# Reworked softmax shift computation in the attention stage: scaled source score, three shift steps per graph instead of four, renumbered semaphore waits

A Trainium2 kernel in raw Bass, reviewed for correctness before it was run.

## The reference

~~~python
import numpy as np
import jax
import jax.numpy as jnp
def _softmax(x, axis=-1):
    return jax.nn.softmax(x, axis=axis)
def _gelu(x):
    return jax.nn.gelu(x, approximate=True)
def _silu(x):
    return jax.nn.silu(x)
def _sigmoid(x):
    return jax.nn.sigmoid(x)
def _layernorm(x, axis=-1, eps=1e-05):
    m = jnp.mean(x, axis=axis, keepdims=True)
    v = jnp.var(x, axis=axis, keepdims=True)
    return (x - m) / jnp.sqrt(v + eps)
def _scatter_add(tgt, idx, src, axis=0):
    return tgt.at[idx].add(src)
def _segment_sum(src, seg, n):
    return jax.ops.segment_sum(src, seg, n)
kernel_name = 'mk_adj_ffn_d1_adj_r2_af7ca8'
def setup_inputs(seed: int=0):
    np.random.seed(seed)
    _w = jnp.asarray
    def _rec_inputs():
        import jax
        import jax.numpy as jnp
        _gk = jax.random.key(seed)
        x = 7.22e-05 + 1 * jax.random.normal(jax.random.fold_in(_gk, 1), (16, 512, 128), jnp.float32)
        _w = (1.0 + jnp.arange(512, dtype=jnp.float32)) ** (-0.5)
        _w = _w / _w.mean()
        _pij = jnp.clip(0.00390625 * _w[:, None] * _w[None, :], 0.0, 1.0)
        _a = jax.random.uniform(jax.random.fold_in(_gk, 2), (16, 512, 512)) < _pij
        adj = _a.astype(jnp.int32)
        return (x, adj)
    x, adj = _rec_inputs()
    def _L0_gnn_setup():
        import jax, jax.numpy as jnp
        import numpy as np
        B, N, IN_F, OUT_F = (32, 512, 128, 128)
        ALPHA = 0.2
        NEG_INF = -9000000000000000.0
        key = jax.random.key(seed)
        k1, k2, k3, k4 = jax.random.split(key, 4)
        h = jax.random.normal(k1, (B, N, IN_F), dtype=jnp.float32)
        adj = jax.random.randint(k2, (B, N, N), 0, 2, dtype=jnp.int32)
        W = jax.random.normal(k3, (OUT_F, IN_F), dtype=jnp.float32) * 0.05
        a = jax.random.normal(k4, (1, 2 * OUT_F), dtype=jnp.float32) * 0.05
        return {'h': h, 'adj': adj, 'W': W, 'a': a}
    _L0_gnn_all = _L0_gnn_setup()
    _L0_gnn_in = {k: v for k, v in _L0_gnn_all.items() if k in ('W', 'a')}
    del _L0_gnn_all
    def _L0_ffn_setup():
        import math
        import jax, jax.numpy as jnp
        import numpy as np
        CAPACITY_FACTOR = 1.25
        TOP_K = 2
        LN_EPS = 1e-05
        def _layer_norm(x, gamma, beta):
            mu = jnp.mean(x, axis=-1, keepdims=True)
            var = jnp.var(x, axis=-1, keepdims=True)
            return (x - mu) * jax.lax.rsqrt(var + LN_EPS) * gamma + beta
        key = jax.random.key(seed)
        ks = jax.random.split(key, 4)
        B, S, D, F, E = (8, 2048, 128, 256, 8)
        x = jax.random.normal(ks[0], (B, S, D), dtype=jnp.float32)
        Wr = jax.random.normal(ks[1], (D, E), dtype=jnp.float32) / np.sqrt(D)
        br = jnp.zeros((E,), jnp.float32)
        W1 = jax.random.normal(ks[2], (E, D, F), dtype=jnp.float32) / np.sqrt(D)
        b1 = jnp.zeros((E, F), jnp.float32)
        W2 = jax.random.normal(ks[3], (E, F, D), dtype=jnp.float32) / np.sqrt(F)
        b2 = jnp.zeros((E, D), jnp.float32)
        gamma = jnp.ones((D,), jnp.float32)
        beta = jnp.zeros((D,), jnp.float32)
        return {'x': x, 'Wr': Wr, 'br': br, 'W1': W1, 'b1': b1, 'W2': W2, 'b2': b2, 'gamma': gamma, 'beta': beta}
    _L0_ffn_all = _L0_ffn_setup()
    _L0_ffn_in = {k: v for k, v in _L0_ffn_all.items() if k in ('Wr', 'br', 'W1', 'b1', 'W2', 'b2', 'gamma', 'beta')}
    del _L0_ffn_all
    return {'x': x, 'adj': adj, 'L0_gnn_W': _L0_gnn_in['W'], 'L0_gnn_a': _L0_gnn_in['a'], 'L0_ffn_Wr': _L0_ffn_in['Wr'], 'L0_ffn_br': _L0_ffn_in['br'], 'L0_ffn_W1': _L0_ffn_in['W1'], 'L0_ffn_b1': _L0_ffn_in['b1'], 'L0_ffn_W2': _L0_ffn_in['W2'], 'L0_ffn_b2': _L0_ffn_in['b2'], 'L0_ffn_gamma': _L0_ffn_in['gamma'], 'L0_ffn_beta': _L0_ffn_in['beta']}
def reference(x, adj, L0_gnn_W, L0_gnn_a, L0_ffn_Wr, L0_ffn_br, L0_ffn_W1, L0_ffn_b1, L0_ffn_W2, L0_ffn_b2, L0_ffn_gamma, L0_ffn_beta):
    import jax
    import jax.numpy as jnp
    def _L0_gnn_ref(h, adj, W, a):
        import jax, jax.numpy as jnp
        import numpy as np
        B, N, IN_F, OUT_F = (32, 512, 128, 128)
        ALPHA = 0.2
        NEG_INF = -9000000000000000.0
        Wh = jnp.einsum('bni,oi->bno', h, W)
        a1 = a[0, :OUT_F]
        a2 = a[0, OUT_F:]
        si = Wh @ a1
        sj = Wh @ a2
        e = jax.nn.leaky_relu(si[:, :, None] + sj[:, None, :], negative_slope=ALPHA)
        attention = jnp.where(adj > 0, e, NEG_INF)
        attention = jax.nn.softmax(attention, axis=-1)
        h_prime = jnp.einsum('bij,bjo->bio', attention, Wh)
        return jax.nn.elu(h_prime)
    def _L0_ffn_ref(x, Wr, br, W1, b1, W2, b2, gamma, beta):
        import math
        import jax, jax.numpy as jnp
        import numpy as np
        CAPACITY_FACTOR = 1.25
        TOP_K = 2
        LN_EPS = 1e-05
        def _layer_norm(x, gamma, beta):
            mu = jnp.mean(x, axis=-1, keepdims=True)
            var = jnp.var(x, axis=-1, keepdims=True)
            return (x - mu) * jax.lax.rsqrt(var + LN_EPS) * gamma + beta
        B, S, D = x.shape
        E = Wr.shape[1]
        N = B * S
        K = TOP_K
        logits = jnp.mean(x, axis=1) @ Wr + br
        routing_weights = jax.nn.softmax(logits, axis=-1)
        capacity = float(math.ceil(N * CAPACITY_FACTOR / E))
        expected_loads = routing_weights.sum(axis=0) * (N / B)
        scale = jnp.where(expected_loads > capacity, capacity / expected_loads, 1.0)
        routing_weights = jax.nn.softmax(routing_weights * scale, axis=-1)
        rw_tok = jnp.broadcast_to(routing_weights[:, None, :], (B, S, E)).reshape(N, E)
        top_w, top_i = jax.lax.top_k(rw_tok, K)
        top_w = jax.nn.softmax(top_w, axis=-1)
        xf = x.reshape(N, D)
        h = jax.nn.gelu(jnp.einsum('nd,edf->enf', xf, W1) + b1[:, None, :], approximate=False)
        y = jnp.einsum('enf,efd->end', h, W2) + b2[:, None, :]
        w_dense = jnp.zeros((N, E), x.dtype).at[jnp.arange(N)[:, None], top_i].add(top_w)
        out = jnp.einsum('ne,end->nd', w_dense, y).reshape(B, S, D)
        out = _layer_norm(out + x, gamma, beta)
        return out
    x = x + _L0_gnn_ref(_layernorm(x, axis=-1), adj, L0_gnn_W, L0_gnn_a)
    x = x + _L0_ffn_ref(_layernorm(x, axis=-1), L0_ffn_Wr, L0_ffn_br, L0_ffn_W1, L0_ffn_b1, L0_ffn_W2, L0_ffn_b2, L0_ffn_gamma, L0_ffn_beta)
    return x
_drawn_inputs = setup_inputs
def setup_inputs(seed=0):
    import zlib
    import numpy as np
    out = dict(_drawn_inputs(seed))
    spreads = {'L0_ffn_br': (0.0, 0.1),
     'L0_ffn_b1': (0.0, 0.381),
     'L0_ffn_b2': (0.0, 0.28),
     'L0_ffn_gamma': (1.0, 0.2),
     'L0_ffn_beta': (0.0, 0.1)}
    factors = {}
    for name, (base, spread) in spreads.items():
        noise = np.random.default_rng([zlib.crc32(name.encode()), seed]).standard_normal(out[name].shape)
        drawn = base * np.exp(spread * noise) if base else spread * noise
        out[name] = jnp.asarray(drawn.astype(out[name].dtype))
    for name, factor in factors.items():
        out[name] = (out[name] * factor).astype(out[name].dtype)
    return out
~~~

## The kernel before

This version passed the check below.

Parts that the change does not touch are left out, as marked.

~~~python
from contextlib import ExitStack
import concourse.bass as bass
from concourse import mybir
F32 = mybir.dt.float32
F32R = mybir.dt.float32r
BF16 = mybir.dt.bfloat16
I32 = mybir.dt.int32
U32 = mybir.dt.uint32
ALU = mybir.AluOpType
ACT = mybir.ActivationFunctionType
AX_X = mybir.AxisListType.X
P = 128
MASKED = float(2**53)
ALPHA = 0.2
LN_EPS = 1e-5
CAPACITY_FACTOR = 1.25
TOP_K = 2
def gat_moe_kernel(nc, x, adj, gnn_w, gnn_a, w_router, b_router, w1, b1, w2, b2, gamma, beta, out):
    B, N, D = x.shape
    E, _, F = w1.shape
    T = N // P
    FC = F // P
    KC = TOP_K * FC
    WHX = D + 3
    BANK = 512
# ... lines 26 to 30 left out
    with ExitStack() as ctx:
        def sb(name, shape, dt=F32):
            return ctx.enter_context(nc.sbuf_tensor(name, shape, dt))
        def psum(name, shape, dt=F32):
            return ctx.enter_context(nc.psum_tensor(name, shape, dt))
        def sem(name):
            return ctx.enter_context(nc.semaphore(name))
# ... lines 38 to 42 left out
        ones = sb("ones", [P, P])
        idle_in = sb("idle_in", [P, N], BF16)
        minus_half = sb("minus_half", [P, T])
        gnn_w_sb = sb("gnn_w_sb", [P, D])
        a_src = sb("a_src", [P, 1])
        a_dst = sb("a_dst", [P, 1])
        w_stats = sb("w_stats", [P, 6])
        w_mean = sb("w_mean", [P, 2])
        gnn_w_centred = sb("gnn_w_centred", [P, D])
        wh_weights = sb("wh_weights", [P, D + 2])
        beta_less_one = sb("beta_less_one", [P, D])
        gamma_bc = sb("gamma_bc", [P, D])
        mask = sb("mask", [P, T, N], BF16)
        xnt = sb("xnt", [P, N])
        whx = [sb(f"whx{i}", [P, T, WHX]) for i in range(3)]
        masked_even = sb("masked_even", [P, T, N])
        leaky = sb("leaky", [P, T, N])
        logit = sb("logit", [P, T, N])
        prob_t = sb("prob_t", [P, T, N])
        dst_max = sb("dst_max", [P, T])
        z_max = sb("z_max", [P, T])
        row_max = sb("row_max", [P, T])
        shift_pos = [sb(f"shift_pos{i}", [P, T]) for i in range(2)]
        shift_neg = sb("shift_neg", [P, T])
        inv_sum = sb("inv_sum", [P, T])
        bn12 = [sb(f"bn12_{i}", [P, 2, T, 3]) for i in range(2)]
        var12 = sb("var12", [P, 2, T])
        rstd12 = [sb(f"rstd12_{i}", [P, 2, T]) for i in range(4)]
        bn2 = sb("bn2", [P, T, 6])
        mv2 = sb("mv2", [P, T, 2])
        veps2 = sb("veps2", [P, T])
        nm2 = sb("nm2", [P, T])
        rstd2 = sb("rstd2", [P, T])
        nb2 = [sb(f"nb2_{i}", [P, T]) for i in range(2)]
        bn3 = sb("bn3", [P, T, 6])
        mv3 = [sb(f"mv3_{i}", [P, T, 2]) for i in range(2)]
        veps3 = sb("veps3", [P, T])
        nm3 = sb("nm3", [P, T])
        rstd3 = [sb(f"rstd3_{i}", [P, T]) for i in range(2)]
        nb3 = [sb(f"nb3_{i}", [P, T]) for i in range(2)]
        wr_sb = sb("wr_sb", [P, E])
        br_sb = sb("br_sb", [B, E])
        b1_sb = sb("b1_sb", [E, F])
# ... lines 86 to 107 left out
        b2_spread = nc.dram_tensor("b2_spread", [B, D], F32, kind="Internal")
# ... lines 109 to 111 left out
        with ExitStack() as attention:
            def early(name, shape, dt=F32):
                return attention.enter_context(nc.sbuf_tensor(name, shape, dt))
# ... lines 115 to 129 left out
        tr_ps = banks[:, 0, :]
        dst_ps = banks[:, 1, :]
        wh_ps = banks[:, 2:4, :].rearrange("p b (u n) -> p (b u) n", u=2)
        lt_ps = [banks[:, 4, :], banks[:, 5, :]]
# ... lines 134 to 147 left out
        s_dconst = sem("vector_constants")
        s_centre = sem("gnn_weights_centred")
        s_prep_ps = sem("gnn_weights_in_psum")
        s_prep = sem("gnn_weights_ready")
        s_bn1 = sem("bn1_stats")
# ... lines 153 to 218 left out
        END = B - 2
        NORM_LAG = 5
        PAIRS = T // 2
        WARM = (11, 3, 2, 7)
# ... lines 223 to 225 left out
        def _(sp):
# ... lines 227 to 237 left out
            sp.dma_start(gnn_w_sb[:], gnn_w).then_inc(s_gw, 16)
            sp.dma_start(a_src[:], gnn_a[0:1, 0:D].rearrange("a d -> d a")).then_inc(s_gw, 16)
            sp.dma_start(a_dst[:], gnn_a[0:1, D:2 * D].rearrange("a d -> d a")).then_inc(s_gw, 16)
            load_x(0)
# ... lines 242 to 289 left out
        def _(pool):
# ... lines 291 to 295 left out
            nc.gpsimd.iota(expert_iota[:], pattern=[[1, E]], base=0, channel_multiplier=0,
                           allow_small_or_imprecise_dtypes=True).then_inc(s_const, 1)
            pool.wait_ge(s_const, 3)
            def load_adj(b):
# ... lines 300 to 302 left out
            def norms(b):
# ... lines 304 to 319 left out
                nc.gpsimd.tensor_scalar(var12[:, kinds, :], bn[:, kinds, :, 2], 1.0 / D, LN_EPS, ALU.mult,
                                        ALU.add).then_inc(s_norm, 1)
                if second:
                    nc.gpsimd.tensor_scalar(nm2[:], bn[:, 1, :, 1], -1.0, 0.0, ALU.mult, ALU.add).then_inc(s_n2, 1)
                pool.wait_ge(s_norm, 2 * b + 1)
                nc.gpsimd.tensor_tensor(rstd[:, kinds, :], var12[:, kinds, :],
                                        minus_half[:].unsqueeze(1).to_broadcast([P, 2, T])[:, kinds, :],
                                        ALU.pow).then_inc(s_norm, 1)
                if second:
                    pool.wait_ge(s_norm, 2 * b + 2)
                    pool.wait_ge(s_n2, 2 * c + 1)
                    nc.gpsimd.tensor_tensor(nb2[b % 2][:], nm2[:], rstd[:, 1, :], ALU.mult).then_inc(s_n2, 1)
            def scale_x2(b):
                c = b + NORM_LAG
# ... lines 334 to 336 left out
                for t in range(T):
                    tile = slice(t * D, (t + 1) * D)
                    nc.gpsimd.tensor_scalar(x_all[:, b, tile], x1_all[:, b, tile], rstd12[c % 4][:, 1, t:t + 1],
                                            nb2[c % 2][:, t:t + 1], ALU.mult, ALU.add).then_inc(s_x2, 1)
            def norm2_last_pair(i):
                pair = slice(2 * i, 2 * i + 2)
                pool.wait_ge(s_mv2, 2 * i + 2)
                nc.gpsimd.tensor_scalar(veps2[:, pair], mv2[:, pair, 1], LN_EPS, 1.0, ALU.add, ALU.mult).then_inc(s_n2e, 1)
                pool.wait_ge(s_n2e, 1 + 2 * i)
                nc.gpsimd.tensor_tensor(rstd2[:, pair], veps2[:, pair], minus_half[:, pair], ALU.pow).then_inc(s_n2e, 1)
# ... lines 347 to 365 left out
            pool.wait_ge(s_gb, 32)
            nc.gpsimd.tensor_scalar(beta_less_one[:], beta_less_one[:], -1.0, 1.0, ALU.add, ALU.mult).then_inc(s_const, 1)
            pool.wait_ge(s_const, 4)
            pool.wait_ge(s_idx, 1)
# ... lines 370 to 381 left out
            def norm3(b):
# ... lines 383 to 388 left out
                pool.wait_ge(s_mv3, T * b + T)
                nc.gpsimd.tensor_scalar(veps3[:], mv3[par][:, :, 1], LN_EPS, 1.0, ALU.add, ALU.mult).then_inc(s_pch3, 1)
                nc.gpsimd.tensor_scalar(nm3[:], mv3[par][:, :, 0], -1.0, 0.0, ALU.mult, ALU.add).then_inc(s_pch3, 1)
                pool.wait_ge(s_pch3, base + 2)
                nc.gpsimd.tensor_tensor(rstd3[par][:], veps3[:], minus_half[:], ALU.pow).then_inc(s_pch3, 1)
                pool.wait_ge(s_pch3, base + 3)
                nc.gpsimd.tensor_tensor(nb3[par][:], nm3[:], rstd3[par][:], ALU.mult).then_inc(s_pch3, 1)
            def step2(n):
                if 0 <= n <= B - 1:
                    norm3(n)
                if n == 0:
                    load_b2(2)
            for n in range(B - 1):
                step2(n)
            b, par = B - 1, (B - 1) % 2
            pool.wait_ge(s_pch3, 4 * (B - 1))
            pool.wait_ge(s_zn, T * (b - 1))
            for t in range(T):
                pool.wait_ge(s_mv3_last, t + 1)
                nc.gpsimd.tensor_scalar(veps3[:, t:t + 1], mv3[par][:, t, 1:2], LN_EPS, 1.0, ALU.add,
                                        ALU.mult).then_inc(s_pow_last, 1)
                pool.wait_ge(s_pow_last, 2 * t + 1)
                nc.gpsimd.tensor_tensor(rstd3[par][:, t:t + 1], veps3[:, t:t + 1], minus_half[:, t:t + 1],
                                        ALU.pow).then_inc(s_pow_last, 1)
        @block.vector
        def _(dve):
            nc.vector.memset(idle_in[:], 1.0).then_inc(s_dconst, 1)
            nc.vector.memset(ones[:], 1.0).then_inc(s_dconst, 1)
            for i in range(3):
                nc.vector.memset(whx[i][:], 1.0).then_inc(s_dconst, 1)
            dve.wait_ge(s_gw, 48)
            nc.vector.bn_stats(w_stats[:], gnn_w_sb[:]).then_inc(s_centre, 1)
            dve.wait_ge(s_centre, 1)
            nc.vector.bn_aggr(w_mean[:], w_stats[:]).then_inc(s_centre, 1)
            dve.wait_ge(s_centre, 2)
            nc.vector.tensor_scalar(gnn_w_centred[:], gnn_w_sb[:], w_mean[:, 0:1], None, ALU.subtract).then_inc(s_centre, 1)
            def stats1(b):
                dve.wait_ge(s_x[b % 4], 16 * (b // 4) + 16)
                if b >= 2:
                    dve.wait_ge(s_norm, 2 * (b - 1))
                for t in range(0, T, 2):
                    nc.vector.bn_stats(bn12[b % 2][:, 0, t:t + 2, :].rearrange("p t k -> p (t k)"),
                                       x_all[:, b, t * D:(t + 2) * D].rearrange("p (t d) -> p d t", t=2)).then_inc(s_bn1, 1)
            def make_mask(b):
                dve.wait_ge(s_adj[b % 2], 16 * (b // 2) + 16)
                nc.vector.tensor_scalar(mask[:], adj_sb[b % 2][:], 0.0, -MASKED, ALU.is_le, ALU.mult).then_inc(s_mask, 1)
            def masked_max(b, t):
                if t == 0:
                    dve.wait_ge(s_mask, b + 1)
                    dve.wait_ge(s_dst, b + 1)
                nc.vector.tensor_tensor_reduce(out=masked_dst[b % 2][:, t, :], in0=mask[:, t, :], in1=dst_ps, scale=1.0,
                                               scalar=-3e38, op0=ALU.add, op1=ALU.max,
                                               accum_out=dst_max[:, t:t + 1]).then_inc(s_md, 1)
            def shift_max(b):
                dve.wait_ge(s_md, T * b + T)
                nc.vector.tensor_tensor(z_max[:], whx[b % 3][:, :, 1], dst_max[:], ALU.add).then_inc(s_shift, 1)
            def shift_row(b):
                dve.wait_ge(s_shift, 4 * b + 1)
                nc.vector.scalar_tensor_tensor(out=row_max[:], in0=z_max[:], scalar=ALPHA, in1=z_max[:], op0=ALU.mult,
                                               op1=ALU.max).then_inc(s_shift, 1)
            def shift_low(b):
                dve.wait_ge(s_shift, 4 * b + 2)
                if b >= 1:
                    dve.wait_ge(s_leaky, T * b)
                nc.vector.scalar_tensor_tensor(out=shift_neg[:], in0=whx[b % 3][:, :, 1], scalar=ALPHA, in1=row_max[:],
                                               op0=ALU.mult, op1=ALU.subtract).then_inc(s_shift, 1)
            def shift_high(b):
                dve.wait_ge(s_shift, 4 * b + 2)
                nc.vector.tensor_tensor(shift_pos[b % 2][:], whx[b % 3][:, :, 1], row_max[:], ALU.subtract).then_inc(s_shift, 1)
            def logits(b, t):
                if t == 0:
                    dve.wait_ge(s_shift, 4 * b + 4)
                dve.wait_ge(s_leaky, T * b + t + 1)
                if b >= 1:
                    dve.wait_ge(s_lt, T * (b - 1) + t + 1)
                nc.vector.scalar_tensor_tensor(out=logit[:, t, :], in0=masked_dst[b % 2][:, t, :],
                                               scalar=shift_pos[b % 2][:, t:t + 1], in1=leaky[:, t, :],
                                               op0=ALU.add, op1=ALU.max).then_inc(s_logit, 1)
            def invert_sums(b):
                if b >= 1:
                    dve.wait_ge(s_hatt, T * b)
                dve.wait_ge(s_av, T * b + T)
                nc.vector.reciprocal(inv_sum[:], av_ps[:, :, D]).then_inc(s_inv, 1)
            def residual_pos(b):
                dve.wait_ge(s_hatt, T * b + T)
                nc.vector.scalar_tensor_tensor(out=x1_part[:], in0=h_att[:].rearrange("p t d -> p (t d)"), scalar=0.0,
                                               in1=x_all[:, b, :], op0=ALU.max, op1=ALU.add).then_inc(s_x1p, 1)
            def residual_neg(b):
                dve.wait_ge(s_hexp, b + 1)
                dve.wait_ge(s_x1p, b + 1)
                nc.vector.scalar_tensor_tensor(out=x1_all[:, b, :], in0=h_exp[:], scalar=1.0, in1=x1_part[:],
                                               op0=ALU.min, op1=ALU.add).then_inc(s_x1, 1)
            def stats2(b):
                dve.wait_ge(s_x1, b + 1)
# ... lines 483 to 485 left out
                    nc.vector.bn_stats(bn12[(b + NORM_LAG) % 2][:, 1, t:t + 2, :].rearrange("p t k -> p (t k)"),
                                       x1_all[:, b, t * D:(t + 2) * D].rearrange("p (t d) -> p d t", t=2)).then_inc(s_bn2, 1)
            def scale_x2_last(t):
                tile = slice(t * D, (t + 1) * D)
                dve.wait_ge(s_n2e, 2 + 2 * (t // 2))
                nc.vector.tensor_scalar(x_all[:, B - 1, tile], x1_all[:, B - 1, tile], mv2[:, t, 0:1], rstd2[:, t:t + 1],
                                        ALU.subtract, ALU.mult).then_inc(s_x2e, 1)
            def split_w1_lo(part):
                es = slice(part * E // 4, (part + 1) * E // 4)
                dve.wait_ge(s_w1hi, part + 1)
                nc.vector.tensor_tensor(w1_parts[:, es, 1, :], w1_parts[:, es, 1, :].bitcast(F32),
                                        w1_parts[:, es, 0, :].bitcast(F32), ALU.subtract).then_inc(s_w1lo, 1)
            def step(n):
                if 0 <= n - 2 <= END:
                    residual_neg(n - 2)
                if 0 <= n + 4 <= B - 1:
                    stats1(n + 4)
                if 0 <= n <= B - 1:
                    shift_low(n)
                if 0 <= n - 2 <= END:
                    stats2(n - 2)
                if 0 <= n <= B - 1:
                    shift_high(n)
                if 0 <= n + 1 <= B - 1:
                    masked_max(n + 1, 0)
                if 0 <= n <= B - 1:
                    logits(n, 0)
                if 0 <= n <= B - 1:
                    logits(n, 1)
                if 0 <= n - 1 <= END:
                    invert_sums(n - 1)
                if 0 <= n + 1 <= B - 1:
                    masked_max(n + 1, 1)
                if 0 <= n <= B - 1:
                    logits(n, 2)
                if 0 <= n + 1 <= B - 1:
                    masked_max(n + 1, 2)
                if 0 <= n <= B - 1:
                    logits(n, 3)
                if 0 <= n + 1 <= B - 1:
                    masked_max(n + 1, 3)
                if 0 <= n - 1 <= END:
                    residual_pos(n - 1)
                if 0 <= n + 1 <= B - 1:
                    shift_max(n + 1)
                if 0 <= n + 2 <= B - 1:
                    make_mask(n + 2)
                if 0 <= n + 1 <= B - 1:
                    shift_row(n + 1)
            stats1(0)
            stats1(1)
            make_mask(0)
            for t in range(T):
                masked_max(0, t)
            shift_max(0)
            shift_row(0)
            shift_low(0)
            shift_high(0)
            stats1(2)
            make_mask(1)
            logits(0, 0)
            masked_max(1, 0)
            logits(0, 1)
            masked_max(1, 1)
            logits(0, 2)
            masked_max(1, 2)
            logits(0, 3)
            masked_max(1, 3)
            shift_max(1)
            stats1(3)
            shift_row(1)
            shift_low(1)
            shift_high(1)
            make_mask(2)
            stats1(4)
            stats1(5)
            masked_max(2, 0)
            logits(1, 0)
            logits(1, 1)
            invert_sums(0)
            masked_max(2, 1)
            logits(1, 2)
            masked_max(2, 2)
            logits(1, 3)
            masked_max(2, 3)
            residual_pos(0)
            shift_max(2)
            make_mask(3)
            shift_row(2)
            for n in range(2, B - 1):
                step(n)
            residual_neg(END - 1)
            shift_low(B - 1)
            stats2(END - 1)
            shift_high(B - 1)
            logits(B - 1, 0)
            logits(B - 1, 1)
            invert_sums(END)
            logits(B - 1, 2)
            logits(B - 1, 3)
            split_w1_lo(0)
            residual_pos(END)
            def split_x2t_lo(b):
                par = b % 2
                if b >= 2:
                    dve.wait_ge(s_hid_ps, KC * (b - 1))
                dve.wait_ge(s_hi, b + 1)
                nc.vector.tensor_tensor(x2t_lo[par][:], x2t_all[:, b, :], x2t_hi[par][:].bitcast(F32),
                                        ALU.subtract).then_inc(s_x2lo, 1)
            def invert_tile(t):
                b = B - 1
                if t == 0:
                    dve.wait_ge(s_hatt, T * b)
                dve.wait_ge(s_av, T * b + t + 1)
                nc.vector.reciprocal(inv_sum[:, t:t + 1], last_av_ps[t][:, D:D + 1]).then_inc(s_inv, 1)
            def residual_pos_tile(t):
                b, tile = B - 1, slice(t * D, (t + 1) * D)
                dve.wait_ge(s_hatt, T * b + t + 1)
                nc.vector.scalar_tensor_tensor(out=x1_part[:, tile], in0=h_att[:, t, :], scalar=0.0,
                                               in1=x_all[:, b, tile], op0=ALU.max, op1=ALU.add).then_inc(s_x1p, 1)
            def residual_neg_tile(t):
                b, tile = B - 1, slice(t * D, (t + 1) * D)
                dve.wait_ge(s_hexp, b + t + 1)
                dve.wait_ge(s_x1p, b + t + 1)
                nc.vector.scalar_tensor_tensor(out=x1_all[:, b, tile], in0=h_exp[:, tile], scalar=1.0,
                                               in1=x1_part[:, tile], op0=ALU.min, op1=ALU.add).then_inc(s_x1, 1)
            def stats_tile(t):
                b, tile = B - 1, slice(t * D, (t + 1) * D)
# ... lines 614 to 649 left out
            def row_softmax(src, dst, s, n_act):
                link(nc.vector.reduce_max(s[:, 0:1], src, AX_X))
                link(nc.vector.tensor_scalar(s[:, 1:2], s[:, 0:1], -1.0, None, ALU.mult))
                dve.wait_ge(s_ract, n_act)
                link(nc.vector.reciprocal(s[:, 3:4], s[:, 2:3]))
                link(nc.vector.tensor_scalar(dst, r_exp[:], s[:, 3:4], None, ALU.mult))
            dve.wait_ge(s_rw, 64)
            dve.wait_ge(s_rps, 1)
# ... lines 658 to 660 left out
            link(nc.vector.scalar_tensor_tensor(out=r_logit[:], in0=r_ps[0:B, 0:E], scalar=1.0 / N, in1=br_sb[:],
                                                op0=ALU.mult, op1=ALU.add))
            link(nc.vector.reduce_max(r_s1[:, 0:1], r_logit[:], AX_X))
            link(nc.vector.tensor_scalar(r_s1[:, 1:2], r_s1[:, 0:1], -1.0, None, ALU.mult))
            router_steps["shifted"] = rc[0]
            split_x2t_lo(0)
            dve.wait_ge(s_ract, 1)
            link(nc.vector.reciprocal(r_s1[:, 3:4], r_s1[:, 2:3]))
            link(nc.vector.tensor_scalar(r_weight[:], r_exp[:], r_s1[:, 3:4], None, ALU.mult))
            router_steps["weighted"] = rc[0]
            split_w1_lo(3)
# ... lines 672 to 711 left out
            def add_b2(b):
# ... lines 713 to 715 left out
                nc.vector.tensor_tensor(x_all[:, b, :].rearrange("p (t d) -> p t d", t=T),
                                        x_all[:, b, :].rearrange("p (t d) -> p t d", t=T),
                                        b2_mix[:, b, :].unsqueeze(1).to_broadcast([P, T, D]), ALU.add).then_inc(s_x2b, 1)
            def add_beta(b):
                par = b % 2
                nc.vector.tensor_tensor(x1_all[:, b, :].rearrange("p (t d) -> p t d", t=T),
                                        x1_all[:, b, :].rearrange("p (t d) -> p t d", t=T),
                                        beta_less_one[:].unsqueeze(1).to_broadcast([P, T, D]), ALU.add).then_inc(s_x1b, 1)
            def sum_z(b):
                par = b % 2
                dve.wait_ge(s_y, b + 1)
                dve.wait_ge(s_x2b, b + 1)
                if b >= 2:
                    dve.wait_ge(s_zn, T * (b - 1))
                nc.vector.tensor_tensor(zs[par], y_ps[par], x_all[:, b, :], ALU.add).then_inc(s_z, 1)
            def stats3(b):
                par = b % 2
# ... lines 733 to 744 left out
            def scale_gamma(b):
# ... lines 746 to 749 left out
                nc.vector.tensor_tensor(zg.rearrange("p (t d) -> p t d", t=T), zn[par].rearrange("p (t d) -> p t d", t=T),
                                        gamma_bc[:].unsqueeze(1).to_broadcast([P, T, D]), ALU.mult).then_inc(s_zg, 1)
            def finish(b):
                par = b % 2
# ... lines 754 to 756 left out
                dve.wait_ge(s_x1b, b + 1)
                nc.vector.tensor_tensor(out_sb[par], zg, x1_all[:, b, :], ALU.add).then_inc(s_o, 1)
            dve.wait_ge(s_gb, 32)
            dve.wait_ge(s_x2, T * END)
# ... lines 761 to 788 left out
            def gamma_tile(t):
                par, tile = 1, slice(t * D, (t + 1) * D)
                nc.vector.scalar_tensor_tensor(out=zn[par][:, tile], in0=last_y_ps[t], scalar=mv3[par][:, t, 0:1],
                                               in1=gamma_bc[:], op0=ALU.subtract, op1=ALU.mult).then_inc(s_zg_last, 1)
            def out_tile(t):
                b, par, tile = B - 1, 1, slice(t * D, (t + 1) * D)
# ... lines 795 to 799 left out
                nc.vector.scalar_tensor_tensor(out=out_sb[par][:, tile], in0=zn[par][:, tile],
                                               scalar=rstd3[par][:, t:t + 1], in1=x1_all[:, b, tile], op0=ALU.mult,
                                               op1=ALU.add).then_inc(s_o_last, 1)
            def last_stats(t):
                b, par = B - 1, (B - 1) % 2
# ... lines 805 to 826 left out
            dve.wait_ge(s_mv3_last, 3)
            gamma_tile(2)
            last_stats(3)
            out_tile(1)
            dve.wait_ge(s_mv3_last, 4)
            gamma_tile(3)
            out_tile(2)
            out_tile(3)
        @block.scalar
        def _(act):
            def copy_xnt(b):
                act.wait_ge(s_xt_ps, b + 1)
                if b >= 1:
                    act.wait_ge(s_wh_ps, b)
                nc.scalar.copy(xnt[:], tr_ps).then_inc(s_xt, 1)
            def copy_wh(b):
                act.wait_ge(s_wh_ps, b + 1)
                if b < 3:
                    act.wait_ge(s_dconst, 5)
                else:
                    act.wait_ge(s_av, T * (b - 2))
                    act.wait_ge(s_shift, 4 * (b - 2))
                act.wait_ge(s_norm, 2 * b + 2)
                for t in range(T):
                    nc.scalar.activation(whx[b % 3][:, t, 0:D + 2], wh_ps[:, t, 0:D + 2], ACT.Copy,
                                         scale=rstd12[b % 4][:, 0, t:t + 1]).then_inc(s_wh, 1)
            def leaky_part(b, t):
                if t == 0:
                    act.wait_ge(s_shift, 4 * b + 3)
                if b >= 1:
                    act.wait_ge(s_logit, T * (b - 1) + t + 1)
                nc.scalar.activation(leaky[:, t, :], masked_dst[b % 2][:, t, :], ACT.Identity,
                                     bias=shift_neg[:, t:t + 1], scale=ALPHA).then_inc(s_leaky, 1)
            def normalize(b):
                act.wait_ge(s_inv, b + 1)
                if b >= 1:
                    act.wait_ge(s_hexp, b)
                    act.wait_ge(s_x1p, b)
                for t in range(T):
                    nc.scalar.activation(h_att[:, t, :], av_ps[:, t, 0:D], ACT.Copy,
                                         scale=inv_sum[:, t:t + 1]).then_inc(s_hatt, 1)
            def exp_h(b):
                act.wait_ge(s_hatt, T * b + T)
                if b >= 1:
                    act.wait_ge(s_x1, b)
                nc.scalar.activation(h_exp[:], h_att[:].rearrange("p t d -> p (t d)"), ACT.Exp).then_inc(s_hexp, 1)
            def last_normalize(t):
                b = B - 1
                if t == 0:
                    act.wait_ge(s_hexp, b)
# ... lines 877 to 935 left out
            copy_xnt(0)
            act.wait_ge(s_prep_ps, 1)
            nc.scalar.copy(wh_weights[:], dst_ps[:, 0:D + 2]).then_inc(s_prep, 1)
            copy_wh(0)
            copy_xnt(1)
# ... lines 941 to 1036 left out
        def _(pe):
            def keep_busy(times, unread=lt_ps[0]):
                for _ in range(times):
                    nc.tensor.matmul(unread, idle_in[:, 0:P], idle_in[:], start=True, stop=True)
            def transpose_x(b):
                if b >= 5:
# ... lines 1043 to 1046 left out
                for t in range(T):
                    last = nc.tensor.transpose(tr_ps[:, t * P:(t + 1) * P], x_all[:, b, t * D:(t + 1) * D], ident[:])
                last.then_inc(s_xt_ps, 1)
            def project(b):
# ... lines 1051 to 1053 left out
                for t in range(T):
                    last = nc.tensor.matmul(wh_ps[:, t, 0:D + 2], xnt[:, t * P:(t + 1) * P], wh_weights[:],
                                            start=True, stop=True)
                last.then_inc(s_wh_ps, 1)
            def spread_dst(b):
# ... lines 1059 to 1061 left out
                for t in range(T):
                    last = nc.tensor.transpose(dst_ps[:, t * P:(t + 1) * P], whx[b % 3][:, t, 0:1].to_broadcast([P, P]),
                                               ident[:])
                last.then_inc(s_dst, 1)
            def transpose_x2(b):
# ... lines 1067 to 1070 left out
                else:
                    pe.wait_ge(s_x2, T * b + T)
                pe.wait_ge(s_xt, min(b + 5, B))
                if b >= 1:
                    pe.wait_ge(s_x2t, b)
                for t in range(T):
                    last = nc.tensor.transpose(tr_ps[:, t * P:(t + 1) * P], x_all[:, b, t * D:(t + 1) * D], ident[:])
                last.then_inc(s_x2t_ps, 1)
            def transpose_logits(b, t):
# ... lines 1080 to 1082 left out
                for c in range(T):
                    last = nc.tensor.transpose(lt_ps[t % 2][:, c * P:(c + 1) * P], logit[:, t, c * P:(c + 1) * P],
                                               ident[:])
                last.then_inc(s_lt, 1)
            def attend(b, t):
# ... lines 1088 to 1095 left out
                for c in range(T):
                    last = nc.tensor.matmul(into[:, 0:D + 1], prob_t[:, t, c * P:(c + 1) * P],
                                            whx[b % 3][:, c, 2:WHX], start=(c == 0), stop=(c == T - 1))
                last.then_inc(s_av, 1)
            def step(n):
# ... lines 1101 to 1109 left out
                    transpose_logits(n, 1)
                if 0 <= n + 2 <= B - 1:
                    project(n + 2)
                if 0 <= n <= B - 1:
                    transpose_logits(n, 2)
                if 0 <= n <= B - 1:
                    attend(n, 0)
                if 0 <= n <= B - 1:
                    transpose_logits(n, 3)
                if 0 <= n <= B - 1:
                    attend(n, 1)
                if 0 <= n + 2 <= B - 1:
                    spread_dst(n + 2)
                if 0 <= n <= B - 1:
                    attend(n, 2)
            pe.wait_ge(s_dconst, 1)
            keep_busy(8)
            pe.wait_ge(s_dconst, 2)
            pe.wait_ge(s_const, 1)
            transpose_x(0)
            pe.wait_ge(s_gw, 48)
            pe.wait_ge(s_centre, 3)
            nc.tensor.transpose(dst_ps[:, 2:D + 2], gnn_w_centred[:], ident[:])
            nc.tensor.matmul(dst_ps[:, 0:1], gnn_w_centred[:], a_dst[:], start=True, stop=True)
            nc.tensor.matmul(dst_ps[:, 1:2], gnn_w_centred[:], a_src[:], start=True, stop=True).then_inc(s_prep_ps, 1)
            pe.wait_ge(s_prep, 1)
            project(0)
            keep_busy(5)
            spread_dst(0)
            transpose_x(1)
            keep_busy(2)
            project(1)
            keep_busy(5)
            spread_dst(1)
            transpose_x(2)
            keep_busy(5)
            transpose_logits(0, 0)
            keep_busy(3, lt_ps[1])
            project(2)
            transpose_logits(0, 1)
            transpose_logits(0, 2)
            attend(0, 0)
            transpose_logits(0, 3)
            attend(0, 1)
            spread_dst(2)
            attend(0, 2)
# ... lines 1156 to 1167 left out
            def stay_warm(times):
                for _ in range(times):
                    nc.tensor.matmul(lt_ps[0], mask[:, 0, 0:P], mask[:, 1, :], start=True, stop=True)
            transpose_x2(B - 3)
            stay_warm(WARM[0])
# ... lines 1173 to 1175 left out
            for t in range(T):
                pe.wait_ge(s_x2e, t + 1)
                last = nc.tensor.matmul(r_ps[:, 64:65], x_all[:, B - 1, t * D:(t + 1) * D], ones[:, 0:1],
                                        start=(t == 0), stop=(t == T - 1))
            last.then_inc(s_rps, 1)
            pe.wait_ge(s_rw, 64)
            pe.wait_ge(s_x2t, B - 1)
            pe.wait_ge(s_rdve, router_steps["summed"])
            nc.tensor.matmul(r_ps[0:B, 0:E], x2_sum[:], wr_sb[:], start=True, stop=True).then_inc(s_rps, 1)
            transpose_x2(B - 1)
            stay_warm(WARM[2])
            pe.wait_ge(s_rdve, router_steps["weighted"])
            nc.tensor.matmul(r2_ps[0:B, 0:E], ones[0:B, 0:B], r_weight[:], start=True, stop=True).then_inc(s_rps, 1)
            stay_warm(WARM[3])
            pe.wait_ge(s_rdve, router_steps["onehot"])
            for k in range(TOP_K):
                last = nc.tensor.transpose(r_ps[0:E, 16 * k:16 * k + B], onehot[:, k, :], ident[0:B, 0:B])
            last.then_inc(s_rps, 1)
            def select_b1():
                pe.wait_ge(s_rdve, router_steps["transposed"])
                oh = onehot_t[:].rearrange("e b k -> e (b k)")
                for c in range(FC):
                    last = nc.tensor.matmul(r2_ps[:, 64 + c * B * TOP_K:64 + (c + 1) * B * TOP_K],
                                            b1_sb[:, c * P:(c + 1) * P], oh, start=True, stop=True)
                last.then_inc(s_rps, 1)
            def spread_gates():
                pe.wait_ge(s_rdve, router_steps["gated"])
                nc.tensor.matmul(r_ps[:, 64:64 + B * TOP_K], ones[0:B, :], w_diag[:].rearrange("b c k -> b (c k)"),
                                 start=True, stop=True).then_inc(s_rps, 1)
            def mix_b2():
                pe.wait_ge(s_rdve, router_steps["dense"])
                nc.tensor.matmul(r2_ps[0:B, 128:128 + D], w_dense_t[:], b2_sb[:], start=True, stop=True).then_inc(s_rps, 1)
            def hidden_part(b, between=(None,) * KC):
                par = b % 2
                first = b == 0
# ... lines 1211 to 1213 left out
                for kc in range(KC):
# ... lines 1215 to 1220 left out
                    hi, lo = w1_pair[b % 3][:, k, 0, columns], w1_pair[b % 3][:, k, 1, columns]
                    nc.tensor.matmul(hid_ps[kc], lo, x2t_hi[par][:], start=True, stop=False)
                    nc.tensor.matmul(hid_ps[kc], hi, x2t_lo[par][:], start=False, stop=False)
                    nc.tensor.matmul(hid_ps[kc], hi, x2t_hi[par][:], start=False,
                                     stop=True).then_inc(s_hid_ps, 1)
                    if between[kc] is not None:
                        between[kc]()
# ... lines 1228 to 1268 left out
_INS = ['x', 'adj', 'L0_gnn_W', 'L0_gnn_a', 'L0_ffn_Wr', 'L0_ffn_br', 'L0_ffn_W1', 'L0_ffn_b1', 'L0_ffn_W2', 'L0_ffn_b2',
        'L0_ffn_gamma', 'L0_ffn_beta']
_OUTS = [((16, 512, 128), 'float32')]
def kernel(**inputs):
# ... lines 1273 to 1278 left out
    for name in _INS:
        a = _np.ascontiguousarray(inputs[name])
        arrays[f"in_{name}_dram"] = a
        args.append(nc.dram_tensor(f"in_{name}_dram", a.shape, _mybir.dt.from_np(a.dtype), kind="ExternalInput").ap())
    for i, (shape, dtype) in enumerate(_OUTS):
        dt = _mybir.dt.from_np(_np.dtype(dtype))
        args.append(nc.dram_tensor(f"out_{i}_dram", shape, dt, kind="ExternalOutput").ap())
# ... lines 1286 to 1289 left out
~~~

## The change

The per-row softmax shift is derived with one Vector instruction fewer per graph. The source attention vector is multiplied by 1 − ALPHA once during preparation, so column 1 of `whx` holds 0.8·s. The two biases then become `shift_pos = min(-m, 0.8s - 0.2m)` and `shift_neg = shift_pos - 0.8s`, where m is the masked maximum of the destination score. `row_max` disappears, `s_shift` advances by three per graph, and `shift_high` moves to the end of the previous step.

~~~diff
--- before.py
+++ after.py
@@ -60,9 +60,9 @@
         logit = sb("logit", [P, T, N])
         prob_t = sb("prob_t", [P, T, N])
         dst_max = sb("dst_max", [P, T])
         z_max = sb("z_max", [P, T])
-        row_max = sb("row_max", [P, T])
+        a_src_scaled = sb("a_src_scaled", [P, 1])
         shift_pos = [sb(f"shift_pos{i}", [P, T]) for i in range(2)]
         shift_neg = sb("shift_neg", [P, T])
         inv_sum = sb("inv_sum", [P, T])
         bn12 = [sb(f"bn12_{i}", [P, 2, T, 3]) for i in range(2)]
@@ -417,11 +417,12 @@
             for i in range(3):
                 nc.vector.memset(whx[i][:], 1.0).then_inc(s_dconst, 1)
             dve.wait_ge(s_gw, 48)
             nc.vector.bn_stats(w_stats[:], gnn_w_sb[:]).then_inc(s_centre, 1)
+            nc.vector.tensor_scalar(a_src_scaled[:], a_src[:], 1.0 - ALPHA, None, ALU.mult).then_inc(s_centre, 1)
             dve.wait_ge(s_centre, 1)
             nc.vector.bn_aggr(w_mean[:], w_stats[:]).then_inc(s_centre, 1)
-            dve.wait_ge(s_centre, 2)
+            dve.wait_ge(s_centre, 3)
             nc.vector.tensor_scalar(gnn_w_centred[:], gnn_w_sb[:], w_mean[:, 0:1], None, ALU.subtract).then_inc(s_centre, 1)
             def stats1(b):
                 dve.wait_ge(s_x[b % 4], 16 * (b // 4) + 16)
                 if b >= 2:
@@ -440,25 +441,22 @@
                                                scalar=-3e38, op0=ALU.add, op1=ALU.max,
                                                accum_out=dst_max[:, t:t + 1]).then_inc(s_md, 1)
             def shift_max(b):
                 dve.wait_ge(s_md, T * b + T)
-                nc.vector.tensor_tensor(z_max[:], whx[b % 3][:, :, 1], dst_max[:], ALU.add).then_inc(s_shift, 1)
-            def shift_row(b):
-                dve.wait_ge(s_shift, 4 * b + 1)
-                nc.vector.scalar_tensor_tensor(out=row_max[:], in0=z_max[:], scalar=ALPHA, in1=z_max[:], op0=ALU.mult,
-                                               op1=ALU.max).then_inc(s_shift, 1)
+                nc.vector.scalar_tensor_tensor(out=z_max[:], in0=dst_max[:], scalar=-ALPHA, in1=whx[b % 3][:, :, 1],
+                                               op0=ALU.mult, op1=ALU.add).then_inc(s_shift, 1)
+            def shift_high(b):
+                dve.wait_ge(s_shift, 3 * b + 1)
+                nc.vector.scalar_tensor_tensor(out=shift_pos[b % 2][:], in0=dst_max[:], scalar=-1.0, in1=z_max[:],
+                                               op0=ALU.mult, op1=ALU.min).then_inc(s_shift, 1)
             def shift_low(b):
-                dve.wait_ge(s_shift, 4 * b + 2)
+                dve.wait_ge(s_shift, 3 * b + 2)
                 if b >= 1:
                     dve.wait_ge(s_leaky, T * b)
-                nc.vector.scalar_tensor_tensor(out=shift_neg[:], in0=whx[b % 3][:, :, 1], scalar=ALPHA, in1=row_max[:],
-                                               op0=ALU.mult, op1=ALU.subtract).then_inc(s_shift, 1)
-            def shift_high(b):
-                dve.wait_ge(s_shift, 4 * b + 2)
-                nc.vector.tensor_tensor(shift_pos[b % 2][:], whx[b % 3][:, :, 1], row_max[:], ALU.subtract).then_inc(s_shift, 1)
+                nc.vector.tensor_tensor(shift_neg[:], shift_pos[b % 2][:], whx[b % 3][:, :, 1], ALU.subtract).then_inc(s_shift, 1)
             def logits(b, t):
                 if t == 0:
-                    dve.wait_ge(s_shift, 4 * b + 4)
+                    dve.wait_ge(s_shift, 3 * b + 3)
                 dve.wait_ge(s_leaky, T * b + t + 1)
                 if b >= 1:
                     dve.wait_ge(s_lt, T * (b - 1) + t + 1)
                 nc.vector.scalar_tensor_tensor(out=logit[:, t, :], in0=masked_dst[b % 2][:, t, :],
@@ -503,10 +501,8 @@
                 if 0 <= n <= B - 1:
                     shift_low(n)
                 if 0 <= n - 2 <= END:
                     stats2(n - 2)
-                if 0 <= n <= B - 1:
-                    shift_high(n)
                 if 0 <= n + 1 <= B - 1:
                     masked_max(n + 1, 0)
                 if 0 <= n <= B - 1:
                     logits(n, 0)
@@ -530,18 +526,17 @@
                     shift_max(n + 1)
                 if 0 <= n + 2 <= B - 1:
                     make_mask(n + 2)
                 if 0 <= n + 1 <= B - 1:
-                    shift_row(n + 1)
+                    shift_high(n + 1)
             stats1(0)
             stats1(1)
             make_mask(0)
             for t in range(T):
                 masked_max(0, t)
             shift_max(0)
-            shift_row(0)
+            shift_high(0)
             shift_low(0)
-            shift_high(0)
             stats1(2)
             make_mask(1)
             logits(0, 0)
             masked_max(1, 0)
@@ -552,11 +547,10 @@
             logits(0, 3)
             masked_max(1, 3)
             shift_max(1)
             stats1(3)
-            shift_row(1)
+            shift_high(1)
             shift_low(1)
-            shift_high(1)
             make_mask(2)
             stats1(4)
             stats1(5)
             masked_max(2, 0)
@@ -570,15 +564,14 @@
             masked_max(2, 3)
             residual_pos(0)
             shift_max(2)
             make_mask(3)
-            shift_row(2)
+            shift_high(2)
             for n in range(2, B - 1):
                 step(n)
             residual_neg(END - 1)
             shift_low(B - 1)
             stats2(END - 1)
-            shift_high(B - 1)
             logits(B - 1, 0)
             logits(B - 1, 1)
             invert_sums(END)
             logits(B - 1, 2)
@@ -844,16 +837,16 @@
                 if b < 3:
                     act.wait_ge(s_dconst, 5)
                 else:
                     act.wait_ge(s_av, T * (b - 2))
-                    act.wait_ge(s_shift, 4 * (b - 2))
+                    act.wait_ge(s_shift, 3 * (b - 2))
                 act.wait_ge(s_norm, 2 * b + 2)
                 for t in range(T):
                     nc.scalar.activation(whx[b % 3][:, t, 0:D + 2], wh_ps[:, t, 0:D + 2], ACT.Copy,
                                          scale=rstd12[b % 4][:, 0, t:t + 1]).then_inc(s_wh, 1)
             def leaky_part(b, t):
                 if t == 0:
-                    act.wait_ge(s_shift, 4 * b + 3)
+                    act.wait_ge(s_shift, 3 * b + 3)
                 if b >= 1:
                     act.wait_ge(s_logit, T * (b - 1) + t + 1)
                 nc.scalar.activation(leaky[:, t, :], masked_dst[b % 2][:, t, :], ACT.Identity,
                                      bias=shift_neg[:, t:t + 1], scale=ALPHA).then_inc(s_leaky, 1)
@@ -1127,12 +1120,12 @@
             pe.wait_ge(s_dconst, 2)
             pe.wait_ge(s_const, 1)
             transpose_x(0)
             pe.wait_ge(s_gw, 48)
-            pe.wait_ge(s_centre, 3)
+            pe.wait_ge(s_centre, 4)
             nc.tensor.transpose(dst_ps[:, 2:D + 2], gnn_w_centred[:], ident[:])
             nc.tensor.matmul(dst_ps[:, 0:1], gnn_w_centred[:], a_dst[:], start=True, stop=True)
-            nc.tensor.matmul(dst_ps[:, 1:2], gnn_w_centred[:], a_src[:], start=True, stop=True).then_inc(s_prep_ps, 1)
+            nc.tensor.matmul(dst_ps[:, 1:2], gnn_w_centred[:], a_src_scaled[:], start=True, stop=True).then_inc(s_prep_ps, 1)
             pe.wait_ge(s_prep, 1)
             project(0)
             keep_busy(5)
             spread_dst(0)
~~~

## The check

The check is the build for the chip, then a run in the instruction-level simulator with its race detector on. The run must end, and the outputs must be finite and agree with the reference within bounds. The ways it can end:

A. it passes
B. a data race: two accesses to the same memory (SBUF, PSUM or DRAM) that nothing orders, a PSUM bank conflict among them
C. a semaphore race: a wait that different increments can meet, or an increment or clear that is not ordered with a wait and can change what the wait sees
D. deadlock or hang: instructions wait on each other for ever, whether the build finds the cycle, the simulator stops, or the run times out
E. NaN or inf turns up in an output or on the way
F. wrong values: finite, but they differ from the reference by more than the check allows
G. a read of memory that was never written or still holds another tile's data, or an access out of bounds
H. the build refuses the kernel: no space, an operand or instruction that the hardware rules do not allow, or a check of the builder such as low-precision accumulation
I. the chip stops the program with an error

## The review, before the run

**Algebra.** The old code formed row_max = max(s+m, 0.2(s+m)), `shift_pos` = s − row_max and `shift_neg` = 0.2s − row_max.
- s − row_max = min(−m, 0.8s − 0.2m). `shift_max` now writes −0.2m + s' into `z_max`, and `shift_high` takes `dst_max * -1.0` min `z_max`. They match.
- 0.2s − row_max = `shift_pos` − 0.8s. `shift_low` subtracts `whx[b % 3][:, :, 1]` from `shift_pos`, in the right operand order.

Column 1 carries 0.8s because its weight column is now `gnn_w_centred` times `a_src_scaled`. The other visible readers of `whx` take column 0 (`spread_dst`) or `2:WHX` (`attend`), so scaling column 1 touches nothing else.

**Rows with no neighbour.** The adjacency is sparse, so these rows matter.
- m = −2^53 exactly, since the destination score is lost in rounding.
- `z_max` = fp32(0.2)·2^53 + s'. The product is exact and s' vanishes, because the spacing there is 2^27.
- The min against 2^53 keeps fp32(0.2)·2^53, and subtracting s' leaves it unchanged.
- `leaky_part` gives fp32(0.2)·(−2^53) + fp32(0.2)·2^53 = 0, and the positive branch is about −0.8·2^53. Every logit is 0, so attention is uniform as in the reference.

Partly masked rows put hugely negative logits on the masked entries, and the exponential takes those to 0.

**`s_centre`.** The increments are `bn_stats` 1, `a_src_scaled` 2, `bn_aggr` 3 and centring 4.
- `dve.wait_ge(s_centre, 1)` is now issued with two increments outstanding. Both come from the Vector queue, which is strict FIFO, so count 1 is `bn_stats`. The passing version already relies on this: `pe.wait_ge(s_dconst, 1)` waits on the first of several Vector memsets.
- The wait for 3 covers `bn_aggr`.
- `pe.wait_ge(s_centre, 4)` covers both the centred weights and `a_src_scaled`.
- The load of `a_src` is covered by `dve.wait_ge(s_gw, 48)`.

**`s_shift`.** The order per graph is `shift_max` 3b+1, `shift_high` 3b+2, `shift_low` 3b+3.
- `shift_high` waits 3b+1 and `shift_low` waits 3b+2. `logits` and `leaky_part` wait 3b+3.
- `copy_wh(b)` waits 3(b−2), which is the last increment of graph b−3, the previous user of that `whx` slot. That increment is `shift_low`, the last reader of column 1.
- Trips: the prologue runs graphs 0 and 1 in full, plus `shift_max(2)` and `shift_high(2)`. Step n runs `shift_low(n)`, then `shift_max(n+1)` and `shift_high(n+1)`. The last step, n = B−2, covers graph B−1 except `shift_low(B - 1)`, which follows the loop. No count is missing or doubled.

**Buffer reuse.**
- `dst_max` gains a second reader, `shift_high(b)`. `shift_low(b)` waits for it before `masked_max(b + 1, 0)` overwrites the buffer, in the prologue and in `step`.
- `z_max` is rewritten by `shift_max(n+1)`, after `shift_low(n)` has waited for its reader.
- `shift_pos` is written earlier, at the end of step n, into parity (n+1)%2. Its last readers are `logits(n-1, t)`. `logits(n, t)` waits for `leaky_part(n, t)`, which waits for `logits(n-1, t)`, so the slot is free.
- `shift_neg` keeps the wait on `s_leaky` at T·b.

**Deadlock.** `shift_high` takes no new wait on another engine. `shift_low` keeps its former place and waits.

**Build.** The `tensor_scalar(..., None, ALU.mult)` and `scalar_tensor_tensor` forms are already used here. `a_src_scaled` is fp32 [P, 1] like `a_src`, and is smaller than the removed `row_max`.

**Numerics.** The score path changes by rounding only. With a neighbour present, the maximum logit is still 0 up to rounding.

**Least trusted.** The early `s_centre` wait with two outstanding increments, and any use of `row_max`, `s_shift` or `s_centre` in lines not shown. The first is closed by FIFO order. The second can only be inferred from the consistency of everything visible.

A 93%, B 1.5%, C 1.5%, D 1%, E 0.3%, F 1.5%, G 0.2%, H 0.8%, I 0.2%

Forecast: A

## The result

The version passed the check. It also gave the right result on a Trainium2 chip.

## An earlier try

An earlier version of this change deadlocked:

~~~text
DeadlockException: Deadlock detected!
simulate(): machine quiescent with 5 timeline(s) still parked — deadlock:
  core 0 I-1145: parked on SemWait { wait: SyncWait { sync_type: semaphore, id: 124, ant_name: Some("mask_ready"), wait_mode: sem_ge_imm, wait_value: Some(4), wait_reg: None }, receive_overhead_ns: 8 }
  core 0 I-1714: parked on SemWait { wait: SyncWait { sync_type: semaphore, id: 127, ant_name: Some("leaky_ready"), wait_mode: sem_ge_imm, wait_value: Some(5), wait_reg: None }, receive_overhead_ns: 11 }
  core 0 I-2966: parked on SemWait { wait: SyncWait { sync_type: semaphore, id: 126, ant_name: Some("row_shift_chain"), wait_mode: sem_ge_imm, wait_value: Some(7), wait_reg: None }, receive_overhead_ns: 4 }
  core 0 I-4127: parked on SemWait { wait: SyncWait { sync_type: semaphore, id: 128, ant_name: Some("logit_ready"), wait_mode: sem_ge_imm, wait_value: Some(5), wait_reg: None }, receive_overhead_ns: 12 }
  core 0 I-71: parked on SemWait { wait: SyncWait { sync_type: semaphore, id: 124, ant_name: Some("mask_ready"), wait_mode: sem_ge_imm, wait_value: Some(4), wait_reg: None }, receive_overhead_ns: 0 }
  Core 0: DVE waits for ACT, ACT waits for DVE.
[cut]
~~~

From that version to this one:

~~~diff
--- before.py
+++ after.py
@@ -832,26 +832,26 @@
                 if b >= 1:
                     act.wait_ge(s_wh_ps, b)
                 nc.scalar.copy(xnt[:], tr_ps).then_inc(s_xt, 1)
             def copy_wh(b):
                 act.wait_ge(s_wh_ps, b + 1)
                 if b < 3:
                     act.wait_ge(s_dconst, 5)
                 else:
                     act.wait_ge(s_av, T * (b - 2))
-                    act.wait_ge(s_shift, 4 * (b - 2))
+                    act.wait_ge(s_shift, 3 * (b - 2))
                 act.wait_ge(s_norm, 2 * b + 2)
                 for t in range(T):
                     nc.scalar.activation(whx[b % 3][:, t, 0:D + 2], wh_ps[:, t, 0:D + 2], ACT.Copy,
                                          scale=rstd12[b % 4][:, 0, t:t + 1]).then_inc(s_wh, 1)
             def leaky_part(b, t):
                 if t == 0:
-                    act.wait_ge(s_shift, 4 * b + 3)
+                    act.wait_ge(s_shift, 3 * b + 3)
                 if b >= 1:
                     act.wait_ge(s_logit, T * (b - 1) + t + 1)
                 nc.scalar.activation(leaky[:, t, :], masked_dst[b % 2][:, t, :], ACT.Identity,
                                      bias=shift_neg[:, t:t + 1], scale=ALPHA).then_inc(s_leaky, 1)
             def normalize(b):
                 act.wait_ge(s_inv, b + 1)
                 if b >= 1:
                     act.wait_ge(s_hexp, b)
                     act.wait_ge(s_x1p, b)
~~~

## Which parts matter

Each of these was run through the same check:

- the change without its part at lines 855 to 1134 (from `act.wait_ge(s_shift, 4 * b + 3)`) of the kernel before: failed with a data race ("RaceCondition: Single-core race (core 0) / READ(gnn_w_centred) without proper synchronization with prior op WRITE(gnn_w_centred) which is DVE instruction #9, but this READ is only synchronized with DVE instructions through #8. / Prior Instruction I-1646 : DVE TensorScalarPtr wait:S[gnn_weights_centred]>=3 out=[dt.float32@gnn_w_centred_set:[[128, 128], [1, 128]]] in=[dt.float32@gnn_w_sb_set:[[128, 128], [1, 128]], dt.float32@w_mean_set:[[2, 128], [1, 1]]] op0=AluOpType.subtract reverse0=False op1=AluOpType.bypass reverse1=False apply_transpose=False is_te")

## Why

The change renumbers two semaphore chains and rewrites the shift formula. It holds because every shown wait whose count changed was moved to the new count and each touched buffer's last reader is still waited for.

**`s_shift`, three increments per graph.** For graph b, `shift_max` makes the count 3b+1, `shift_high` 3b+2 and `shift_low` 3b+3. `leaky_part` reads `shift_neg`, so it needs 3b+3, as in `act.wait_ge(s_shift, 3 * b + 3)`.

The earlier try shows the cost of a stale factor. There the Scalar engine still waited for 4b+3. For b = 0 that is 3, which graph 0 supplies. For b = 1 it is 7.

In Vector code order, `shift_low(1)` brings the count to 6. Next come `make_mask(2)`, `stats1(4)`, `stats1(5)`, `masked_max(2, 0)` and `logits(1, 0)`. Only after those comes `shift_max(2)`, which would make it 7.

`logits(1, 0)` waits for `s_leaky` at 5, which `leaky_part(1, 0)` must supply, and that is parked on 7. The trace prints both waits: `leaky_ready` at 5 and `row_shift_chain` at 7, with "DVE waits for ACT, ACT waits for DVE".

The stale `4 * (b - 2)` in `copy_wh` was also wrong. At b = 15 it asks for 52, while 16 graphs give 48. That stall was never reached, so it is a count and not a run.

**`s_centre`, four increments.** The order is `bn_stats` 1, `a_src_scaled` 2, `bn_aggr` 3, centring 4. The left-out run kept the Tensor engine's wait at 3 and raced on `gnn_w_centred`: the read was synchronised "only ... through #8", while the write is Vector instruction #9.

Counting five memsets, then `bn_stats` 6, `a_src_scaled` 7, `bn_aggr` 8 and centring 9 gives the same numbers. So `pe.wait_ge(s_centre, 4)` is needed.

That run also reverted `leaky_part`'s wait and the use of `a_src_scaled`. The race was the failure reported, so it does not test those two alone.

On the Vector side, `dve.wait_ge(s_centre, 3)` guards `w_mean`. At 2, centring could start with `bn_aggr` unfinished (not run).

**The wait for 1 with two increments pending.** Both increments come from the Vector queue, in order. The detector accepted it in the passing run.

**Buffer reuse.** `shift_high(b)` is now a late reader of `dst_max`. `shift_low(b)` waits for 3b+2 and stands before `masked_max(b + 1, 0)` in both the prologue and `step`. `shift_high(n + 1)` writes the `shift_pos` slot last read by `logits(n-1, t)`. `logits(n, t)` precedes it and waits for `leaky_part(n, t)`, which waits for `s_logit` at T(n−1)+t+1. `copy_wh(b)` waits for 3(b−2), the count made by `shift_low(b-3)`, the last reader of column 1 in that `whx` slot.

**Values.** With column 1 holding 0.8s, min(−m, 0.8s − 0.2m) equals s − max(s+m, 0.2(s+m)), and subtracting 0.8s gives the other bias. In a row with no neighbour the score is lost beside 2^53, and the leaky branch gives exactly 0 for every column. That row result is derived on paper; the passing comparison agrees but does not isolate it.

**Not settled.** No run removed the formula parts or the Vector-side waits one at a time.

## On a chip

The version also gave the right result on a Trainium2 chip, so little is left open, though how many runs or inputs that covers is not shown. The Trainium skill's VectorE page reports stale same-engine reads as measured when no semaphore separates two dependent Vector instructions. By the code, the changed chain puts a semaphore wait before each dependent step.

## The review in hindsight

The forecast was right. The deciding step was counting `s_shift` as 3b+1, 3b+2, 3b+3 and checking all its shown waiters on both engines, including `leaky_part` and `copy_wh`. The earlier try deadlocked because the Scalar engine's wait in `leaky_part` still used the factor 4.

The list of `s_centre` increments, with "`pe.wait_ge(s_centre, 4)` covers both the centred weights and `a_src_scaled`", is confirmed from the other side for the centred weights. With the Tensor engine's wait left at 3, the race detector named `gnn_w_centred`.

The first place called least trusted, the wait for 1 with two increments pending, was closed by queue order and did pass. The review could have said more plainly that a stale wait in `leaky_part` would hang at graph 1 and not at graph 0. That is emphasis rather than error.

## What to carry to other kernels

When a change alters how many increments a semaphore gets per trip, list every waiter on every engine and recompute each for the first two trips that use it and for the last. A stale factor can fit trip 0 and hang at trip 1, as 4b+3 against three increments did. When an increment is inserted into a chain that runs once, every wait for a step that increments after it must rise by one, because a wait left behind covers the step before the one it needs, and the left-out run turned that into a data race.
